# A change to a kernel

A Trainium2 kernel in raw Bass. Each change is traced through the code before it is run; then its result is given, and at the end why.

## The inputs

From the reference program:

~~~python
kernel_name = 'mk_seq_postln_d2_jaxref_r8_f668f7'
~~~

The reference program's inputs, by name, type and shape:

~~~text
L0_attn_inp: float32 [16, 256, 128]
L0_attn_W_in: float32 [128, 512]
L0_attn_conv_w: float32 [4, 1, 256]
L0_attn_conv_b: float32 [256]
L0_attn_W_x: float32 [256, 32]
L0_attn_W_dt: float32 [256, 256]
L0_attn_b_dt: float32 [256]
L0_attn_W_out: float32 [256, 128]
L0_attn_A: float32 [256, 16]
L0_attn_D: float32 [256]
L0_ffn_w_gate: float32 [352, 128]
L0_ffn_w_up: float32 [352, 128]
L0_ffn_w_down: float32 [128, 352]
L1_attn_Wq: float32 [128, 128]
L1_attn_Wk: float32 [128, 128]
L1_attn_Wv: float32 [128, 128]
L1_attn_Wo: float32 [128, 128]
L1_attn_lambda_q1: float32 [8]
L1_attn_lambda_k1: float32 [8]
L1_attn_lambda_q2: float32 [8]
L1_attn_lambda_k2: float32 [8]
L1_attn_ln_w: float32 [16]
L1_attn_ln_b: float32 [16]
L1_ffn_k0: bool [256, 512]
L1_ffn_k1: bool [512, 512]
L1_ffn_k2: bool [512, 128]
L1_ffn_s0: float32 []
L1_ffn_s1: float32 []
L1_ffn_s2: float32 []
~~~

## The kernel

This version passes the check below. Parts that the changes do not touch are left out, as marked.

~~~python
import math
from contextlib import ExitStack
import concourse.bass as bass
from concourse import mybir
ALU = mybir.AluOpType
ACT = mybir.ActivationFunctionType
AX = mybir.AxisListType
F32 = mybir.dt.float32
BF16 = mybir.dt.bfloat16
I32 = mybir.dt.int32
U8 = mybir.dt.uint8
P = 128
BATCH, SEQ, DM = 16, 256, 128
TILES = BATCH * SEQ // P
# ... lines 15 to 33 left out
ATT_COLS, ATT_N = layout([
    ("wqkv", 3 * DM), ("wo", DM), ("cos", 2 * DM), ("sin", 2 * DM), ("lam", 32), ("lnwc", 1), ("lnbc", 1),
# ... lines 36 to 41 left out
def wait(eng, sem, value):
    if not (isinstance(value, int) and value <= 0):
        eng.wait_ge(sem, value)
def min_group(a, b):
    return min(a, b) if isinstance(a, int) else a
# ... lines 47 to 109 left out
def mamba_phase(nc, k):
# ... lines 111 to 117 left out
    with ctx:
# ... lines 119 to 134 left out
        xT = sb("xT", [P, 2, SEQ + 3])
# ... lines 136 to 167 left out
        xT_ready = sem("xT_ready")
# ... lines 169 to 217 left out
        def _(dve):
# ... lines 219 to 264 left out
            nc.vector.memset(xT[:], 0.0).then_inc(zeros_ready, 1)
# ... lines 266 to 309 left out
        def _(act):
            def took_xT(m):
                act.wait_ge(x_turned, m + 1)
                nc.scalar.activation(xT[:, :, 1:SEQ + 1], pp[0][:].rearrange("p (a b) -> p a b", a=2),
                                     ACT.Copy).then_inc(xT_ready, 1)
            def took_z(m, c):
                act.wait_ge(z_done, CH * m + c + 1)
                nc.scalar.activation(zraw[:, c], pp[c][:], ACT.Copy).then_inc(z_took, 1)
# ... lines 318 to 328 left out
            def took_bc(m):
                act.wait_ge(bc_done, m + 1)
                wait(act, bc_out, 16 * m)
                nc.scalar.activation(bcs[:], pp[0][0:2 * NS, :], ACT.Copy).then_inc(bc_took, 1)
# ... lines 333 to 347 left out
            def decays(n, i):
# ... lines 349 to 353 left out
                if before[0] >= 0 and not POOL_C[before[1]]:
                    act.wait_ge(hcd_ready, on_dve(before[0], before[1] + 1))
                    nc.scalar.activation(dA[g % RA][:, :, 0:1], zero[:], ACT.Copy)
# ... lines 357 to 386 left out
            nc.scalar.activation(wz[:], pp[1][:, DI:2 * DI], ACT.Copy).then_inc(wz_ready, 1)
# ... lines 388 to 444 left out
        def _(pe):
            def mm(out, lhsT, rhs, start=True, stop=True):
                return nc.tensor.matmul(out, lhsT, rhs, start=start, stop=stop)
# ... lines 448 to 452 left out
            def conv(m, c):
                pe.wait_ge(xT_ready, m + 1)
                wait(pe, z_took, CH * m)
                for t in range(TAPS):
                    last = mm(pp[c][:], wk[:, t, P * c:P * c + P], xT[:, :, t:t + SEQ], t == 0, t == TAPS - 1)
                last.then_inc(conv_done, 1)
            def z_proj(m, c):
# ... lines 460 to 464 left out
                mm(pp[c][:], wz[:, P * c:P * c + P], xT[:, :, 1:SEQ + 1]).then_inc(z_done, 1)
            def bc_proj(m):
                pe.wait_ge(u_ready, CH * m + CH)
                for c in range(CH):
                    last = mm(pp[0][0:2 * NS, :], w_x[:, 2 * NS * c:2 * NS * c + 2 * NS], u[:, m % 2, c],
                              c == 0, c == CH - 1)
                last.then_inc(bc_done, 1)
            def dt_proj(m, mc):
                if mc:
                    pe.wait_ge(bc_took, m + 1)
                for c in range(CH):
                    last = mm(pp[1 - mc][:], w_dt[:, DI * c + P * mc:DI * c + P * mc + P], u[:, m % 2, c],
                              c == 0, c == CH - 1)
                last.then_inc(dt_done, 1)
            def accumulate(n, i):
# ... lines 480 to 487 left out
                if i in (SKIP_AT, SKIP_AT + 1):
                    mm(yac[c][:], diag[:, c], u[:, n % 2, c], False, False)
                mm(yac[c][:], ident, hC[:, g % RH], s == 0, s == NS - 1).then_inc(acc_done, 1)
            def project_out(m):
                pe.wait_ge(y_step, CH * m + CH)
                pe.wait_ge(sp_step, 7 * min(m + 2, GROUPS - 1) + 2)
                for j in range(GT):
                    for c in range(CH):
                        last = mm(pp[1][:, P * j:P * j + P], yg[:, c, P * j:P * j + P],
# ... lines 497 to 520 left out
            mm(pp[1][:], center[:], w_in).then_inc(wcent_done, 1)
# ... lines 522 to 536 left out
def ffn_phase(nc, k):
# ... lines 538 to 540 left out
    with ctx:
# ... lines 542 to 587 left out
        def has(n, lag):
            return not isinstance(n, int) or 0 <= n + lag < GROUPS
        block = ctx.enter_context(nc.Block())
        @block.sync
        def _(sp):
# ... lines 593 to 603 left out
            for slot in range(ATT_RING):
                sp.dma_start(k.vx[:, slot].rearrange("p t h c -> p t (h c)"),
# ... lines 606 to 659 left out
        def _(act):
            for n, dst in enumerate((wgT, wuT)):
                act.wait_ge(w_turned, n + 1)
                nc.scalar.activation(dst[:], (gp[0], up[0])[n][:, 0:HID], ACT.Copy).then_inc(w_copied, 1)
            act.wait_ge(w_turned, 3)
            for c, (_, rows) in enumerate(HC):
                last = nc.scalar.activation(wdT[0:rows, c, :], tx[0:rows, P * c:P * c + P], ACT.Copy)
# ... lines 667 to 670 left out
            def body(n):
# ... lines 672 to 687 left out
                if has(n, -1):
                    for j in range(GT):
# ... lines 690 to 693 left out
                        nc.scalar.activation(hqT[:, j % 2, 0:full], src[:, 0:full], ACT.Copy)
                        rows = HC[-1][1]
                        nc.scalar.activation(hqT[0:rows, j % 2, full], src[0:rows, full], ACT.Copy).then_inc(h_copied, 1)
                if has(n, 1):
                    act.wait_ge(x_turned, n + 2)
                    wait(act, up_ready, GT * (n + 1))
                    nc.scalar.activation(xqT[:], tx[:], ACT.Copy).then_inc(x_copied, 1)
# ... lines 701 to 757 left out
def attention_phase(nc, k):
    NH, HD, MAPS, VW = HEADS, 8, 2 * HEADS, 16
    TS = SEQ // P
# ... lines 761 to 768 left out
    with ctx:
# ... lines 770 to 780 left out
        wqkv, wo = col("wqkv"), col("wo")
# ... lines 782 to 785 left out
        neg_lam = sb("neg_lam", [P, 1])
        wo_w = sb("wo_w", [P, DM])
        lnb = sb("lnb", [P, P])
        xin = sb("xin", [P, TS, P])
        xT = sb("xT", [P, SEQ])
        qkv = sb("qkv", [P, 2, TS, 3 * P])
        rc = sb("rc", [P, TS, 2 * P])
        rs = sb("rs", [P, TS, 2 * P])
        rot = sb("rot", [P, TS, 2 * P])
        qkT = sb("qkT", [P, 2 * SEQ])
        part = sb("part", [P, 3, 2, SEQ], BF16)
        res = sb("res", [P, 2 * SEQ])
        nm = sb("nm", [P, 2, TS, MAPS])
        nmr = sb("nmr", [P, 2, TS, MAPS])
        nmp = sb("nmp", [P, TS, 8, MAPS], BF16)
        nmT = sb("nmT", [3 * MAPS, SEQ], BF16)
        pT = sb("pT", [P, NH, 2, TS, SEQ])
        pvT = sb("pvT", [P, HG, 2 * SEQ])
        rec = sb("rec", [P, HG, TS * GM])
        av = sb("av", [P, TS, HG, 2, GH * VW])
        o = sb("o", [P, TS * NH, VW])
        osq = sb("osq", [P, TS * NH, VW])
        ms = sb("ms", [P, TS * NH])
        eps = sb("eps", [P, TS * NH])
        ms_eps = sb("ms_eps", [P, TS * NH])
        rms = sb("rms", [P, TS * NH])
        on = sb("on", [P, TS, P])
        oT = sb("oT", [P, SEQ])
        r = sb("r", [P, TS, P])
        stats = sb("stats", [P, TS, 6])
        mv = sb("mv", [P, TS, 2])
        veps = sb("veps", [P, TS])
        rstd = sb("rstd", [P, TS])
        nmean = sb("nmean", [P, TS])
        shift = sb("shift", [P, TS])
        neg_one = sb("neg_one", [P, TS])
        scaled = sb("scaled", [P, TS, P])
        s1 = [ps(f"s1{i}", [P, 2, SEQ]) for i in range(2)]
        s2 = [ps(f"s2{i}", [P, TS, SEQ]) for i in range(2)]
        pv = [ps(f"pv{g}", [P, 2, SEQ]) for g in range(HG)]
        ma = ps("ma", [P, 512])
        mb = ps("mb", [P, 512])
        const_ready = sem("const_ready")
        eps_ready = sem("eps_ready")
        lam_chain = sem("lam_chain")
        x_ready = sem("x_ready")
        x_turned = sem("x_turned")
        xT_ready = sem("xT_ready")
        qkv_done = sem("qkv_done")
        qkv_ready = sem("qkv_ready")
        rope = sem("rope")
        v_ready = sem("v_ready")
        qk_turned = sem("qk_turned")
        split_a = sem("split_a")
        split_p = sem("split_p")
        parts_out = sem("parts_out")
        q_in = sem("q_in")
        s1_ready = sem("s1_ready")
        max_ready = sem("max_ready")
        nm_chain = sem("nm_chain")
        nm_turned = sem("nm_turned")
        nmT_ready = sem("nmT_ready")
        nm_in = sem("nm_in")
        s2_ready = sem("s2_ready")
        exp_ready = sem("exp_ready")
        pv_done = sem("pv_done")
        pv_copied = sem("pv_copied")
        pv_turned = sem("pv_turned")
        left = sem("left")
        o_ready = sem("o_ready")
        osq_ready = sem("osq_ready")
        ms_ready = sem("ms_ready")
        rms_chain = sem("rms_chain")
        on_ready = sem("on_ready")
        o_turned = sem("o_turned")
        oT_ready = sem("oT_ready")
        out_done = sem("out_done")
        r_ready = sem("r_ready")
        stat_chain = sem("stat_chain")
        rstd_ready = sem("rstd_ready")
# ... lines 866 to 872 stand in the diff
            with eng.Fori(0, (LAST + 1 - FIRST) // RING) as i:
                for d in range(RING):
                    body(RING * i + d + FIRST, (d + FIRST) % RING)
            for n in range(LAST + 1, BATCH + 3):
                body(n, n % RING)
        def has(n, lag):
            return not isinstance(n, int) or 0 <= n + lag < BATCH
        block = ctx.enter_context(nc.Block())
        @block.sync
        def _(sp):
            def body(n, slot):
                m, s = n + 3, (slot + 3) % RING
                if has(n, 3):
                    sp.wait_ge(split_p, 2 * m + 2)
                    for i in range(2):
                        sp.dma_start(k.parts[i].rearrange("a p t -> p a t"), part[:, :, i, :]).then_inc(parts_out, 16)
                if has(n, 1):
                    sp.wait_ge(nmT_ready, n + 2)
                    for a in range(3):
                        sp.dma_start(qs[MROW + a:MROW + a + 1, (slot + 1) % RING],
                                     nmT[MAPS * a:MAPS * a + MAPS, :]).then_inc(nm_in, 16)
                if has(n, 3):
                    sp.wait_ge(parts_out, 32 * m + 32)
                    q3 = k.parts[0].rearrange("a (d m) t -> (a d) (m t)", m=MAPS)
                    k3 = k.parts[1].rearrange("a (d m) t -> d a (m t)", m=MAPS)
                    sp.dma_start(qs[0:ROWS, s].rearrange("r m t -> r (m t)"),
                                 q3.unsqueeze(1).broadcast_to([3 * HD, 3, MAPS * SEQ])).then_inc(q_in, 16)
                    for a in range(3):
                        sp.dma_start(ks[24 * a:24 * a + 24, s].rearrange("r m t -> r (m t)"), k3).then_inc(q_in, 16)
            blocks(sp, body)
        @block.vector
        def _(dve):
            nc.vector.memset(nmp[:], 0.0).then_inc(const_ready, 1)
            nc.vector.memset(lnb[:], 1.0 - LAM0).then_inc(const_ready, 1)
            dve.wait_ge(k.aprm_loaded, 16)
            lam = col("lam").rearrange("p (a d) -> p a d", a=4)
            nc.vector.tensor_tensor(lam4[:], lam[:, 0:4:2, :], lam[:, 1:4:2, :], ALU.mult).then_inc(lam_chain, 1)
            dve.wait_ge(lam_chain, 1)
            nc.vector.tensor_reduce(lam2[:], lam4[:], AX.X, ALU.add).then_inc(lam_chain, 1)
            nc.vector.tensor_scalar(wo_w[:], wo, col("lnwc"), 1.0 - LAM0, ALU.mult, ALU.mult).then_inc(const_ready, 1)
            dve.wait_ge(const_ready, 2)
            nc.vector.tensor_scalar(lnb[:], lnb[:], col("lnbc"), None, ALU.mult).then_inc(const_ready, 1)
            dve.wait_ge(lam_chain, 3)
            nc.vector.scalar_tensor_tensor(out=neg_lam[:], in0=lam2[:, 0:1], scalar=-1.0, in1=lam2[:, 1:2],
                                           op0=ALU.mult, op1=ALU.add).then_inc(lam_chain, 1)
            dve.wait_ge(lam_chain, 4)
            nc.vector.tensor_scalar(neg_lam[:], neg_lam[:], -LAM0, None, ALU.add).then_inc(lam_chain, 1)
            dve.wait_ge(lam_chain, 5)
            dve.wait_ge(const_ready, 4)
            def row_max(m, slot, i):
                q, pair = divmod(i, MAPS // 2)
                dve.wait_ge(s1_ready, MAPS * m + i + 1)
                if i == 0:
                    wait(dve, nm_chain, 5 * (m - 1))
                nc.vector.tensor_reduce(nm[:, slot % 2, q, 2 * pair:2 * pair + 2], s1[i % 2][:], AX.X, ALU.max,
                                        negate=True).then_inc(max_ready, 1)
            def split_max(m, slot, step):
                b = 5 * m
                src = nm[:, slot % 2]
                if step == 0:
                    dve.wait_ge(max_ready, MAPS * m + MAPS)
                    wait(dve, nm_turned, m)
                    nc.vector.tensor_copy(nmp[:, :, 0], src).then_inc(nm_chain, 1)
                    dve.wait_ge(nm_chain, b + 1)
                    nc.vector.tensor_tensor(nmr[:, 0], src, nmp[:, :, 0], ALU.subtract).then_inc(nm_chain, 1)
                else:
                    dve.wait_ge(nm_chain, b + 2)
                    nc.vector.tensor_copy(nmp[:, :, 1], nmr[:, 0]).then_inc(nm_chain, 1)
                    dve.wait_ge(nm_chain, b + 3)
                    nc.vector.tensor_tensor(nmr[:, 1], nmr[:, 0], nmp[:, :, 1], ALU.subtract).then_inc(nm_chain, 1)
                    dve.wait_ge(nm_chain, b + 4)
                    nc.vector.tensor_copy(nmp[:, :, 2], nmr[:, 1]).then_inc(nm_chain, 1)
            def leave(m, g):
                dve.wait_ge(pv_turned, HG * m + g + 1)
                src = pv[g][:].rearrange("p e t -> p (e t)").rearrange("p (a b) -> p a b", b=32)
                nc.vector.reciprocal(rec[:, g], src[:, :, VW]).then_inc(left, 1)
                dve.wait_ge(left, 4 * m + 2 * g + 1)
                nc.vector.tensor_tensor(av[:, :, g].rearrange("p q e (j v) -> p q (e j) v", v=VW),
                                        src[:, :, 0:VW].rearrange("p (q a) v -> p q a v", q=TS),
                                        rec[:, g].rearrange("p (q a) -> p q a", q=TS).unsqueeze(3).broadcast_to(
                                            [P, TS, GM, VW]), ALU.mult).then_inc(left, 1)
            def difference(m):
                dve.wait_ge(left, 4 * m + 4)
                wait(dve, osq_ready, m)
                pairs = av[:].rearrange("p q g e v -> p (q g) e v")
                nc.vector.scalar_tensor_tensor(out=o[:].rearrange("p (a j) v -> p a (j v)", j=GH), in0=pairs[:, :, 1],
                                               scalar=neg_lam[:, 0:1], in1=pairs[:, :, 0],
                                               op0=ALU.mult, op1=ALU.add).then_inc(o_ready, 1)
            def mean_square(m):
                dve.wait_ge(osq_ready, m + 1)
                wait(dve, rms_chain, 2 * m)
                nc.vector.tensor_reduce(ms[:], osq[:], AX.X, ALU.add).then_inc(ms_ready, 1)
            def head_norm(m):
                dve.wait_ge(rms_chain, 2 * m + 2)
                wait(dve, o_turned, m)
                nc.vector.tensor_tensor(on[:].rearrange("p q (h v) -> p (q h) v", v=VW), o[:],
                                        rms[:].unsqueeze(2).broadcast_to([P, TS * NH, VW]), ALU.mult).then_inc(on_ready, 1)
            def residual(m):
                wait(dve, norm_chain, m)
                dve.wait_ge(out_done, m + 1)
                nc.vector.tensor_tensor(r[:], k.x_all[:, bass.ds(TS * m, TS), :],
                                        ma[:, 0:SEQ].rearrange("p (a b) -> p a b", a=TS), ALU.add).then_inc(r_ready, 1)
                dve.wait_ge(r_ready, m + 1)
                layer_norm_stats(dve, nc, r, stats, mv, veps, stat_chain, 3 * m)
                nc.vector.tensor_scalar(veps[:], mv[:, :, 1], LN_EPS, None, ALU.add).then_inc(stat_chain, 1)
            def body(n, slot):
                for u in range(MAPS):
                    if u >= DELAY and has(n, 2):
                        row_max(n + 2, slot + 2, u - DELAY)
                    if u < DELAY and has(n, 1):
# ... lines 983 to 995 stand in the diff
                    if u == 15 and has(n, -2):
                        residual(n - 2)
            blocks(dve, body)
        @block.gpsimd
        def _(pool):
            nc.gpsimd.memset(eps[:], 1e-8).then_inc(eps_ready, 1)
            nc.gpsimd.memset(neg_one[:], -1.0).then_inc(eps_ready, 1)
            pool.wait_ge(eps_ready, 2)
            pool.wait_ge(k.const_loaded, 16 * k.const_loads)
            pool.wait_ge(k.aprm_loaded, 16)
            def copy_x(m):
                nc.gpsimd.tensor_copy(xin[:], k.x_all[:, bass.ds(TS * m, TS), :]).then_inc(x_ready, 1)
            def rotate(m, s):
                b = 4 * m
                qk = qkv[:, s % 2, :, 0:2 * P]
                pool.wait_ge(qkv_ready, 2 * m + 2)
                for t in range(TS):
                    last = nc.gpsimd.tensor_tensor(rc[:, t].rearrange("p (a c) -> p a c", a=2),
                                                   qk[:, t].rearrange("p (a c) -> p a c", a=2),
                                                   cos[:, t].unsqueeze(1).broadcast_to([P, 2, P]), ALU.mult)
                last.then_inc(rope, 1)
                for h in range(2):
                    for t in range(TS):
                        dst = rs[:, t].rearrange("p (a two c) -> p a two c", two=2, c=MAPS)[:, :, h]
                        src = qk[:, t].rearrange("p (a two c) -> p a two c", two=2, c=MAPS)[:, :, 1 - h]
                        fac = sin[:, t].rearrange("p (a two c) -> p a two c", two=2, c=MAPS)[:, :, h]
                        for z in range(2):
                            last = nc.gpsimd.tensor_tensor(dst[:, 4 * z:4 * z + 4], src[:, 4 * z:4 * z + 4], fac, ALU.mult)
                    last.then_inc(rope, 1)
                pool.wait_ge(rope, b + 3)
                wait(pool, qk_turned, m)
                nc.gpsimd.tensor_tensor(rot[:], rc[:], rs[:], ALU.add).then_inc(rope, 1)
            def values(m, s):
                for t in range(TS):
                    last = nc.gpsimd.tensor_copy(vx[:, s, t, :, 0:VW],
                                                 qkv[:, s % 2, t, 2 * P:3 * P].rearrange("p (h v) -> p h v", v=VW))
                last.then_inc(v_ready, 1)
            def residual_high(m):
                pool.wait_ge(split_a, 3 * m + 2)
                nc.gpsimd.tensor_tensor(res[:], qkT[:], part[:, 0].rearrange("p a t -> p (a t)"),
                                        ALU.subtract).then_inc(split_p, 1)
            def residual_middle(m):
# ... lines 1038 to 1043 stand in the diff
            def normalize(m):
                pool.wait_ge(stat_chain, 3 * m + 3)
                nc.gpsimd.tensor_tensor(rstd[:], veps[:], k.neg_half[:, 0:TS], ALU.pow).then_inc(norm_step, 1)
                nc.gpsimd.tensor_tensor(nmean[:], mv[:, :, 0], neg_one[:], ALU.mult).then_inc(norm_step, 1)
                pool.wait_ge(norm_step, 4 * m + 2)
                nc.gpsimd.tensor_tensor(shift[:], nmean[:], rstd[:], ALU.mult).then_inc(norm_step, 1)
                nc.gpsimd.tensor_tensor(scaled[:], r[:], rstd[:].unsqueeze(2).broadcast_to([P, TS, P]),
                                        ALU.mult).then_inc(norm_step, 1)
                pool.wait_ge(norm_step, 4 * m + 4)
                nc.gpsimd.tensor_tensor(k.x_all[:, bass.ds(TS * m, TS), :], scaled[:],
                                        shift[:].unsqueeze(2).broadcast_to([P, TS, P]), ALU.add).then_inc(norm_chain, 1)
            def body(n, slot):
                if has(n, -3):
                    normalize(n - 3)
                if has(n, 3):
                    residual_high(n + 3)
                    residual_middle(n + 3)
                    values(n + 3, (slot + 3) % RING)
                elif has(n, 5):
                    wait(pool, x_turned, n + 5)
                if has(n, 5):
                    copy_x(n + 5)
                if has(n, 4):
                    rotate(n + 4, slot)
                if has(n, -1):
                    m = n - 1
                    pool.wait_ge(ms_ready, m + 1)
                    nc.gpsimd.tensor_tensor(ms_eps[:], ms[:], eps[:], ALU.add).then_inc(rms_chain, 1)
                    pool.wait_ge(rms_chain, 2 * m + 1)
                    wait(pool, on_ready, m)
                    nc.gpsimd.tensor_tensor(rms[:], ms_eps[:], k.neg_half[:, 0:TS * NH], ALU.pow).then_inc(rms_chain, 1)
            blocks(pool, body)
            pool.wait_ge(norm_chain, BATCH)
        @block.scalar
        def _(act):
            act.wait_ge(lam_chain, 2)
            nc.scalar.activation(lam2[:], lam2[:], ACT.Exp).then_inc(lam_chain, 1)
            def copy_sums(m, g):
                act.wait_ge(pv_done, HG * m + g + 1)
                wait(act, pv_turned, HG * (m - 1) + g + 1)
                nc.scalar.activation(pvT[:, g], pv[g][:].rearrange("p e t -> p (e t)"), ACT.Copy).then_inc(pv_copied, 1)
            def body(n, slot):
                for u in range(MAPS):
                    if has(n, 0):
                        i = MAPS * n + u
                        act.wait_ge(s2_ready, i + 1)
# ... lines 1090 to 1124 stand in the diff
                    if u == 11 and has(n, -1):
                        m = n - 1
                        act.wait_ge(o_ready, m + 1)
                        wait(act, ms_ready, m)
                        nc.scalar.activation(osq[:], o[:], ACT.Square, scale=VW ** -0.5).then_inc(osq_ready, 1)
                    if u == 13 and has(n, 0):
                        copy_sums(n, 0)
            blocks(act, body)
        @block.tensor
        def _(pe):
            ident = k.ident[:]
            pe.wait_ge(k.identb_loaded, 16)
            pe.wait_ge(const_ready, 4)
            pe.wait_ge(k.const_loaded, 16 * k.const_loads)
            pe.wait_ge(k.aprm_loaded, 16)
            def mm(out, lhsT, rhs, start=True, stop=True):
                return nc.tensor.matmul(out, lhsT, rhs, start=start, stop=stop)
            def scores(n, slot, u):
                i = MAPS * n + u
                wait(pe, exp_ready, i - 1)
                for t in range(TS):
                    last = mm(s2[u % 2][:, t], ks[0:KROWS, slot, u, P * t:P * t + P], qs[0:KROWS, slot, u])
                last.then_inc(s2_ready, 1)
            def maxima(m, s, i):
                q, pair = divmod(i, MAPS // 2)
                if i == 0:
                    pe.wait_ge(q_in, 64 * (m + 1))
                wait(pe, max_ready, MAPS * m + i - 1)
                for e in range(2):
                    c = 2 * pair + e
                    last = mm(s1[i % 2][:, e], qs[0:ROWS, s % RING, c, P * q:P * q + P], ks[0:ROWS, s % RING, c])
                last.then_inc(s1_ready, 1)
            def weighted(m, s, g, t):
                if t == 0:
                    pe.wait_ge(exp_ready, MAPS * m + GM * (g + 1))
                    if g == 0:
                        pe.wait_ge(v_ready, m + 1)
                    wait(pe, left, 4 * (m - 1) + 2 * g + 2)
                for j in range(GH):
                    last = mm(pv[g][32 * j:32 * j + 32], vx[:, s, t, GH * g + j], pT[:, GH * g + j, :, t],
                              t == 0, t == TS - 1)
                if t == TS - 1:
                    last.then_inc(pv_done, 1)
            def turn_sums(m, g):
                pe.wait_ge(pv_copied, HG * m + g + 1)
                dst = pv[g][:].rearrange("p e t -> p (e t)")
                for q in range(TS):
                    for e in range(2):
                        at = SEQ * q + P * e
                        last = nc.tensor.transpose(dst[:, at:at + P], pvT[:, g, SEQ * e + P * q:SEQ * e + P * q + P], ident)
                last.then_inc(pv_turned, 1)
            def body(n, slot):
                for u in range(MAPS):
                    if has(n, 0):
                        if u == 0:
                            pe.wait_ge(nm_in, 48 * (n + 1))
                        scores(n, slot, u)
                    if u >= DELAY and has(n, 2):
                        maxima(n + 2, slot + 2, u - DELAY)
                    if u < DELAY and has(n, 1):
                        maxima(n + 1, slot + 1, MAPS - DELAY + u)
                    if u == 0 and has(n, 3):
                        m = n + 3
                        pe.wait_ge(rope, 4 * m + 4)
                        wait(pe, oT_ready, min_group(n - 2, BATCH))
                        for a in range(2):
                            for t in range(TS):
                                at = SEQ * a + P * t
                                last = nc.tensor.transpose(mb[:, at:at + P], rot[:, t, P * a:P * a + P], ident)
# ... lines 1194 to 1227 stand in the diff
                        for t in range(TS):
                            last = nc.tensor.transpose(mb[:, P * t:P * t + P], on[:, t], ident)
                        last.then_inc(o_turned, 1)
                    if u in (10, 11) and has(n, 0):
                        weighted(n, slot, 0, u - 10)
                    if u in (12, 13) and has(n, -2):
                        t = u - 12
                        if t == 0:
                            pe.wait_ge(oT_ready, n - 1)
                            wait(pe, qkv_ready, min_group(2 * (n + 5), 2 * BATCH))
                            wait(pe, nmT_ready, min_group(n + 2, BATCH))
                            wait(pe, r_ready, n - 2)
                        mm(ma[:, P * t:P * t + P], lnb[:], wo, True, False)
                        last = mm(ma[:, P * t:P * t + P], oT[:, P * t:P * t + P], wo_w[:], False, True)
                        if t == TS - 1:
                            last.then_inc(out_done, 1)
                    if u == 14 and has(n, 0):
                        turn_sums(n, 0)
            blocks(pe, body)
def mlp_phase(nc, k, out):
    F = 512
    FC = F // P
    ctx = ExitStack()
    with ctx:
        def sb(name, shape, dt=F32):
            return ctx.enter_context(nc.sbuf_tensor("b_" + name, shape, dt))
        def ps(name, shape, dt=F32):
            return ctx.enter_context(nc.psum_tensor("b_" + name, shape, dt))
        def sem(name):
            return ctx.enter_context(nc.semaphore("b_" + name))
        class Split:
            def __init__(self, name, chunks, ring, slots):
                self.chunks, self.ring = chunks, ring
                self.full = sb(name + "_full", [P, ring, GTOK])
                self.rest = sb(name + "_rest", [P, ring, GTOK])
                self.parts = sb(name + "_parts", [P, slots, chunks, 3, GTOK], BF16)
                self.full_ready, self.high_ready, self.rest_ready, self.middle_ready, self.low_ready = (
                    sem(f"{name}_{x}") for x in ("full", "high", "rest", "middle", "low"))
        kb, scl = k.kb, k.scl
        scl2 = sb("scl2", [P, 2])
        w01 = sb("w01", [P, (1 + FC) * F + FC * DM], BF16)
        w0b = sb("w0b", [P, F], BF16)
        w0, w1 = w01[:, 0:F], w01[:, F:(1 + FC) * F]
        w2 = w01[:, (1 + FC) * F:]
        xin = sb("xin", [P, GT, P])
        X, H1, H2 = Split("x", 1, 1, 2), Split("h1", FC, 2, 2), Split("h2", FC, 2, 2)
        r = sb("r", [P, GT, DM])
        stats = sb("stats", [P, GT, 6])
        mv = sb("mv", [P, GT, 2])
        veps = sb("veps", [P, GT])
        rstd = sb("rstd", [P, GT])
        hp = [ps(f"hp{i}", [P, GTOK]) for i in range(4)]
        gp = [ps(f"gp{i}", [P, GTOK]) for i in range(2)]
        tp = ps("tp", [P, GTOK])
        op = ps("op", [P, GT, DM])
        w_ready = sem("w_ready")
        x_ready = sem("x_ready")
        x_turned = sem("x_turned")
        h1_done = sem("h1_done")
        h2_done = sem("h2_done")
        out_done = sem("out_done")
        r_ready = sem("r_ready")
        stat_chain = sem("stat_chain")
        rstd_ready = sem("rstd_ready")
        norm_chain = sem("norm_chain")
        stored = sem("stored")
        TILES_OF_BLOCK = ([(H1, 1, 0), (H1, 1, 1), (H2, 0, 0), (X, 2, 0), (H1, 1, 2), (H1, 1, 3)]
                          + [(H2, 0, f) for f in range(1, FC)])
        def blocks(eng, body):
            for n in range(-2, 2):
                body(n, n % 2)
            with eng.Fori(0, (GROUPS - 4) // 2) as i:
                body(2 * i + 2, 0)
                body(2 * i + 3, 1)
            for n in range(GROUPS - 2, GROUPS + 2):
                body(n, n % 2)
        def has(n, lag):
            return not isinstance(n, int) or 0 <= n + lag < GROUPS
        def late(n, p, i, lag):
            i -= lag
# ... lines 1308 to 1393 left out
        def _(act):
            act.wait_ge(w_ready, 3)
            def high(tile):
# ... lines 1397 to 1403 left out
                elif s is X:
                    act.wait_ge(x_turned, m + 1)
                    wait(act, X.rest_ready, m)
                    nc.scalar.activation(full_tile(X, c), tp[:], ACT.Copy).then_inc(X.full_ready, 1)
# ... lines 1408 to 1411 left out
                nc.scalar.activation(part_tile(s, p, c, 0), full_tile(s, c), ACT.Copy).then_inc(s.high_ready, 1)
            def middle(tile):
                s, m, p, c, at = tile
                act.wait_ge(s.rest_ready, at + 1)
                nc.scalar.activation(part_tile(s, p, c, 1), rest_tile(s, c), ACT.Copy).then_inc(s.middle_ready, 1)
# ... lines 1417 to 1426 left out
        def _(pe):
            pe.wait_ge(w_ready, 4)
            ident = k.ident[:]
            def mm(out, lhsT, rhs, start=True, stop=True):
                return nc.tensor.matmul(out, lhsT, rhs, start=start, stop=stop)
            def layer1(m, p, chunks):
                pe.wait_ge(X.low_ready, m + 1)
                for f in chunks:
                    wait(pe, H1.full_ready, FC * m + f - 1)
                    for a in range(3):
                        last = mm(gp[f % 2][:], w0[:, P * f:P * f + P], part_tile(X, p, 0, a), a == 0, a == 2)
                    last.then_inc(h1_done, 1)
            def layer2(n, p, f):
# ... lines 1440 to 1442 left out
                for c in range(FC):
                    for a in range(3):
                        last = mm(hp[f][:], w1[:, F * c + P * f:F * c + P * f + P], part_tile(H1, p, c, a),
                                  c == 0 and a == 0, c == FC - 1 and a == 2)
                last.then_inc(h2_done, 1)
            def layer3(m, p):
                pe.wait_ge(H2.low_ready, FC * m + FC)
                wait(pe, r_ready, m)
                for j in range(GT):
                    for c in range(FC):
                        for a in range(3):
                            last = mm(op[:, j], part_tile(H2, p, c, a)[:, P * j:P * j + P], w2[:, DM * c:DM * c + DM],
# ... lines 1455 to 1497 left out
        k.parts = nc.dram_tensor("parts", [2, 3, P, SEQ], BF16, kind="Internal").ap()
# ... lines 1499 to 1525 left out
def kernel(**inputs):
# ... lines 1527 to 1566 left out
    ablocks = {
        "wqkv": np.concatenate([by_dim(i[a + "Wq"]), by_dim(i[a + "Wk"]), i[a + "Wv"].T], axis=1),
# ... lines 1569 to 1593 left out
    out = nc.dram_tensor("out", (BATCH, SEQ, DM), F32, kind="ExternalOutput").ap()
# ... lines 1595 to 1597 left out
~~~

## The check

Each version is built for the chip and then run in the instruction-level simulator with its race detector on. The run must end, and the outputs must be finite and agree with the reference within bounds. A version can fail by a data race, a semaphore race, a deadlock, NaN or inf, wrong values, a read of memory that it has not written, or a refusal by the build. The simulator fills memory that was never written with NaN and refuses most reads of bytes that still belong to an earlier tile. The race detector takes semaphore waits and drains, with what follows from them, as order. Queue order serves between TensorE's matmuls and transposes, except in the row-tile case below; on another engine it does not order a compute instruction's write after an earlier compute instruction's read, whatever the distance. It also counts as data races, when nothing orders them, two engines on one PSUM bank and 32-partition quadrant, reads included; two matmuls from different row tiles of one tiling mode into one bank and quadrant; and two Pool instructions in which different Q7 cores both read or both write the same 16 partitions, the cores being counted from each operand's start partition. A wait on an engine's compute instruction covers its earlier compute instructions. Most reads of SBUF or PSUM bytes last written under another tensor's name are refused, padding included.

## Change 1, to the kernel above

~~~diff
--- before.py
+++ after.py
@@ -866,7 +866,7 @@
         norm_step = sem("norm_step")
         norm_chain = sem("norm_chain")
         FIRST, LAST = 3, BATCH - 6
-        DELAY = 2
+        DELAY = 3
         def blocks(eng, body):
             for n in range(-5, FIRST):
                 body(n, n % RING)
@@ -983,13 +983,13 @@
                         row_max(n + 1, slot + 1, MAPS - DELAY + u)
                     if u == 1 and has(n, -1):
                         leave(n - 1, 0)
-                    if u in (2, 3) and has(n, 1):
-                        split_max(n + 1, slot + 1, u - 2)
-                    if u == 4 and has(n, -2):
+                    if u in (3, 4) and has(n, 1):
+                        split_max(n + 1, slot + 1, u - 3)
+                    if u == 5 and has(n, -2):
                         head_norm(n - 2)
-                    if u == 6 and has(n, -1):
+                    if u == 8 and has(n, -1):
                         leave(n - 1, 1)
-                    if u == 7 and has(n, -1):
+                    if u == 9 and has(n, -1):
                         difference(n - 1)
                     if u == 13 and has(n, -1):
                         mean_square(n - 1)
@@ -1038,6 +1038,7 @@
                 pool.wait_ge(split_a, 3 * m + 3)
                 pool.wait_ge(split_p, 2 * m + 1)
                 wait(pool, pv_done, HG * (m - 3))
+                wait(pool, q_in, 64 * m)
                 wait(pool, x_turned, min_group(m + 2, BATCH))
                 nc.gpsimd.tensor_tensor(part[:, 2].rearrange("p a t -> p (a t)"), res[:],
                                         part[:, 1].rearrange("p a t -> p (a t)"), ALU.subtract).then_inc(split_p, 1)
@@ -1090,35 +1091,35 @@
                         if u % GM == 0:
                             wait(act, pv_done, HG * (n - 1) + u // GM + 1)
                         nc.scalar.activation(pT[:, u // 2, u % 2], s2[u % 2][:], ACT.Exp, scale=float(HD) ** -0.25).then_inc(exp_ready, 1)
-                    if u == 1 and has(n, 3):
+                    if u == 0 and has(n, 3):
                         m = n + 3
                         act.wait_ge(qk_turned, m + 1)
                         wait(act, parts_out, 32 * m)
                         wait(act, split_p, 2 * m)
                         nc.scalar.activation(qkT[:], mb[:], ACT.Copy).then_inc(split_a, 1)
-                    if u == 2 and has(n, 3):
+                    if u == 1 and has(n, 3):
                         nc.scalar.activation(part[:, 0].rearrange("p a t -> p (a t)"), mb[:], ACT.Copy).then_inc(split_a, 1)
-                    if u == 3 and has(n, 4):
+                    if u == 2 and has(n, 4):
                         act.wait_ge(x_turned, n + 5)
                         wait(act, qkv_done, 2 * (n + 4))
                         nc.scalar.activation(xT[:], ma[:, 0:SEQ], ACT.Copy).then_inc(xT_ready, 1)
-                    if u == 4 and has(n, -1):
+                    if u == 3 and has(n, -1):
                         copy_sums(n - 1, 1)
-                    if u == 5 and has(n, 3):
+                    if u == 4 and has(n, 3):
                         act.wait_ge(split_p, 2 * (n + 3) + 1)
                         nc.scalar.activation(part[:, 1].rearrange("p a t -> p (a t)"), res[:], ACT.Copy).then_inc(split_a, 1)
-                    if u == 6 and has(n, 1):
+                    if u in (5, 6) and has(n, 4):
+                        m = n + 4
+                        t = u - 5
+                        act.wait_ge(qkv_done, 2 * m + t + 1)
+                        wait(act, v_ready, m - 1)
+                        nc.scalar.activation(qkv[:, slot % 2, t], (mb, ma)[t][:, 0:3 * P], ACT.Copy).then_inc(qkv_ready, 1)
+                    if u == 8 and has(n, 1):
                         m = n + 1
                         act.wait_ge(nm_turned, m + 1)
                         wait(act, nm_in, 48 * m)
                         nc.scalar.activation(nmT[:], ma[:].bitcast(BF16)[0:3 * MAPS, 0:SEQ], ACT.Copy).then_inc(nmT_ready, 1)
-                    if u in (7, 9) and has(n, 4):
-                        m = n + 4
-                        t = (u - 7) // 2
-                        act.wait_ge(qkv_done, 2 * m + t + 1)
-                        wait(act, v_ready, m - 1)
-                        nc.scalar.activation(qkv[:, slot % 2, t], (mb, ma)[t][:, 0:3 * P], ACT.Copy).then_inc(qkv_ready, 1)
-                    if u == 10 and has(n, -2):
+                    if u == 9 and has(n, -2):
                         act.wait_ge(o_turned, n - 1)
                         wait(act, out_done, n - 2)
                         nc.scalar.activation(oT[:], mb[:, 0:SEQ], ACT.Copy).then_inc(oT_ready, 1)
@@ -1194,34 +1195,32 @@
                         last.then_inc(qk_turned, 1)
                     if u in (1, 2) and has(n, -1):
                         weighted(n - 1, (slot - 1) % RING, 1, u - 1)
-                    if u == 2 and has(n, 4):
+                    if u == 1 and has(n, 4):
                         m = n + 4
                         pe.wait_ge(x_ready, m + 1)
                         wait(pe, r_ready, n - 2)
                         for t in range(TS):
                             last = nc.tensor.transpose(ma[:, P * t:P * t + P], xin[:, t], ident)
                         last.then_inc(x_turned, 1)
-                    if u == 5 and has(n, 1):
+                    if u in (4, 5) and has(n, 4):
+                        m = n + 4
+                        t = u - 4
+                        if t == 0:
+                            pe.wait_ge(xT_ready, m + 1)
+                            wait(pe, split_a, 3 * (n + 3) + 2)
+                        mm((mb, ma)[t][:, 0:3 * P], xT[:, P * t:P * t + P], wqkv).then_inc(qkv_done, 1)
+                    if u == 6 and has(n, -1):
+                        turn_sums(n - 1, 1)
+                    if u == 7 and has(n, 1):
                         pe.wait_ge(nm_chain, 5 * (n + 1) + 5)
-                        wait(pe, xT_ready, min_group(n + 5, BATCH))
+                        wait(pe, qkv_ready, min_group(2 * (n + 5), 2 * BATCH))
                         wait(pe, r_ready, n - 2)
                         mt = ma[:].bitcast(BF16)
                         for t in range(TS):
                             last = nc.tensor.transpose(mt[:, P * t:P * t + P],
                                                        nmp[:, t].rearrange("p a m -> p (a m)"), k.identb[:])
                         last.then_inc(nm_turned, 1)
-                    if u == 5 and has(n, -1):
-                        turn_sums(n - 1, 1)
-                    if u in (6, 8) and has(n, 4):
-                        m = n + 4
-                        t = (u - 6) // 2
-                        if t == 0:
-                            pe.wait_ge(xT_ready, m + 1)
-                            wait(pe, split_a, 3 * (n + 3) + 2)
-                        else:
-                            wait(pe, nmT_ready, n + 2)
-                        mm((mb, ma)[t][:, 0:3 * P], xT[:, P * t:P * t + P], wqkv).then_inc(qkv_done, 1)
-                    if u == 9 and has(n, -2):
+                    if u == 8 and has(n, -2):
                         pe.wait_ge(on_ready, n - 1)
                         wait(pe, qkv_ready, min_group(2 * (n + 4) + 1, 2 * BATCH))
                         wait(pe, split_a, min_group(3 * (n + 3) + 2, 3 * BATCH))
~~~

### Trace

1. Hunks in order.
 a. `DELAY = 2` to 3: `row_max`/`maxima` run one `u` later (s1 banks, `s1_ready`, `max_ready`).
 b. DVE: `split_max` at u=3,4; `head_norm` at 5; `leave(n-1, 1)` at 8; `difference` at 9 (nm, nmp, o, av, pv[1]).
 c. Pool: new `wait(pool, q_in, 64 * m)` in `residual_middle`.
 d. ACT: qkT at u=0, part0 at 1, xT at 2, `copy_sums(n-1, 1)` at 3, part1 at 4, qkv copies at 5,6, nmT at 8, oT at 9 (banks ma, mb, pv[1]).
 e. PE: x transposes at u=1, qkv matmuls at 4,5, `turn_sums(n-1, 1)` at 6, nm transposes at 7 (now waiting `qkv_ready`), o transposes at 8. The `nmT_ready` wait before the ma qkv matmul goes away.

2. Constants. HEADS gives MAPS=16 (`u == 15` is the last, `pairs` and loops agree); GM=8, GH=4, HG=2, TS=2. FIRST=3, LAST=10, and the slot of m=n+3 is `(slot + 3) % RING`. The RING definition is left out. Ring reuse is tested in step 9 as if RING were 4, which is the tightest case that the three-ahead fill allows.

3. DELAY. In body n, u=3..15 serve `maxima(n+2, 0..12)` and u=0..2 serve `maxima(n+1, 13..15)`; `row_max` uses the same split. Block 0: i=0..12 in body -2, 13..15 in body -1, so each i occurs once and in order. PE's `max_ready, MAPS * m + i - 1` asks for the row maximum two back, which is the last reader of s1[i % 2]. At i=0 it asks for 16m-1, so row_max(m-1, 14), DVE u=1 of the same body. Every s1 bank reuse stays ordered.

4. nm on DVE. At u=3 row_max(n+2, 0) comes first and waits `nm_chain` 5(n+1), which finishes split_max(n), the last reader of nm parity n%2. Then split_max(n+1) waits `max_ready` 16(n+1)+16; the last of those, i=15, ran at u=2. Does the already issued row_max(n+2, 0) falsify that count? It can only raise it to 16(n+2)+1, after the sixteen, since one engine increments in queue order. Closed. nmp is guarded by `wait(dve, nm_turned, m)`; nmr follows on the chain waits.

5. head_norm reads o at u=5, difference writes o at u=9. Queue order does not order a write after a read on DVE. `dve.wait_ge(left, 4 * m + 4)` is met only by leave(n-1, 1) at u=8, later than head_norm in the queue, and a wait covers earlier instructions of that engine. ACT's read of o is under `osq_ready`. Closed.

6. Bank ma in body n, in order: x transposes (PE u1), xT copy (ACT u2), qkv t=1 (PE u5), its copy (ACT u6), nm transposes (PE u7), nmT copy (ACT u8), output matmuls (PE u12,13), residual read (DVE u15).
 - qkv t=1 after xT copy: `xT_ready, m + 1` at t=0.
 - nm after both qkv copies: `qkv_ready` 2(n+5), clamped to 32.
 - output after nmT: `nmT_ready` n+2, clamped to 16; also r_ready.
 - next x transposes after residual: body n+1 waits r_ready n-1, which residual(n-2) sets.
 The Trainium skill makes any two engines on one PSUM bank and quadrant a collision, reads included, so the early bodies matter.

7. Early bodies for ma. In body 0 no residual exists, `r_ready` is -2 and skipped, yet body -1's last reader was the nmT copy of block 0. Does x transposing at u=1 overtake it? At u=0 PE executes `pe.wait_ge(nm_in, 48 * (n + 1))` = 48; SP issued those DMAs only after `nmT_ready` 1. So ordered; the same holds in bodies 1 and 2. Bodies -3 to -1 have an ACT qkv t=1 read as last or near-last use: PE u=0 waits rope 4(n+4), and rotate(n+3) waited `qkv_ready, 2 * m + 2`. Body -3: rope 4, from rotate(0), after qkv_ready 2. Closed. Tail: no x transposes after n=11; nm in bodies 12 to 14 has qkv_ready 32 and r_ready n-2.

8. Bank mb: rot transposes (PE u0), two ACT reads (u0, u1), qkv t=0 (PE u4, `split_a` 3(n+3)+2), copy (ACT u5), o transposes (PE u8, `qkv_ready` 2(n+4)+1 and split_a), oT copy (ACT u9). The next body's rot transposes wait `oT_ready` (n+1)-2 = n-1, matching oT of block n-2; in early bodies the rope wait covers the qkv copy. Body 12: split_a 47 with 48 as total; body 13: clamped to 48. Successive o transposes in the tail are separated by the oT_ready wait at u=12. Closed.

9. DRAM `k.parts` and the new wait. SP overwrites parts for m after `split_p` 2m+2; the q_in DMAs of m-1 read them. The Trainium skill says DMAs on one queue are unordered without a completion wait. Each m adds 16 + 3·16 = 64, so 64m means all through m-1. Without it, x_turned at u=1 now precedes maxima at u=3 and would no longer carry that order; the wait supplies it. m=0 is skipped; m=1 waits 64. Can m's own DMAs contribute early? They need split_p 2m+2, which follows this wait, so no. PE's 64(m+1) is likewise unmixed. Slot reuse: pv_done 2(m-3)=2n covers scores and weighted sums of n-1, before qs, ks and vx are refilled.

10. SBUF reuse. xT write waits qkv_done 2(n+4). qkv parity waits `v_ready, m - 1`, after values(n+2) and the earlier rotate(n+2) on Pool. qkT waits split_p 2m and parts_out 32m; part1 waits split_p 2m+1; res is rewritten after split_a 3m+2, itself after split_p 2m. xin: copy_x(n+5) follows x_turned n+5. nmT waits nm_in 48m; oT waits out_done n-2. All hold.

11. pv. copy_sums(n-1, 1) at ACT u3 waits pv_done 2n, from PE u2. turn_sums at PE u6 waits pv_copied 2n; leave at DVE u8 waits pv_turned 2n; weighted(n, 1) in body n+1 waits left 4(n-1)+4. Ordered; pvT is guarded by pv_turned.

12. Cycles? Body n chains: PE u0 rot → ACT u0, u1 → PE u4. PE u1 → ACT u2 → PE u4 → ACT u5; PE u5 → ACT u6 → PE u7 → ACT u8. DVE u4 → PE u7. DVE u5 → PE u8 → ACT u9 → PE u12. PE u6 → DVE u8, u9 → ACT u11 → DVE u13. Scores lag exp by two, so PE u7 needs only exp 5, and ACT u6 needs scores 6.
 ACT u4 needs residual_high(n+3), fed by ACT u1; Pool's preceding work needs DVE body n-1 and ACT body n-1. Pool's q_in wait needs SP body n-1, which needs ACT u8 of body n-1. No edge returns to a later body. In body -3 Pool's q_in wait is skipped; in body -2 it needs SP body -3, which has no nm step. No cycle.

13. Weighing. No new operand, name or allocation appears, so space and legality are untouched. The riskiest access is the x transposing into ma at u=1 over the nmT copy in bodies 0 to 2; `pe.wait_ge(nm_in, 48 * (n + 1))` orders it. The other is parts reuse, closed by the added q_in wait. No fault was found; the forecast is a pass.

Verdict before the run: it passes the check (chance of passing: 91 in 100).

### Result

The version passed the check. It also gave the right result on a Trainium2 chip.

## Why change 1 passed

A near version failed with a data race:

~~~text
RaceCondition: Single-core race (core 0)
WRITE(parts) without proper synchronization with prior op READ(parts) that updates a_q_in to 16, but this WRITE only waited on a_q_in >= 0. Both are SDMA packets (numbered per (queue, engine) ring, over the whole run, in the order their producers registered them): prior is packets on HWDGE queue of SP (qSPDynamicHW) engines 0,1,2,3,4,5,6,7,8,9,10,11 (#89 on engine 0); current is packets on HWDGE queue of SP (qSPDynamicHW) engines 0,1,2,3,4,5,6,7,8,9,10,11,12,13,14,15 (#93 on engine 0): the two DMAs spray these bytes over their engines differently (or the simulator does not know which engine mo [cut]
[cut]
~~~

From that version to this one:

~~~diff
--- before.py
+++ after.py
@@ -1039,4 +1039,5 @@
                 pool.wait_ge(split_p, 2 * m + 1)
                 wait(pool, pv_done, HG * (m - 3))
+                wait(pool, q_in, 64 * m)
                 wait(pool, x_turned, min_group(m + 2, BATCH))
                 nc.gpsimd.tensor_tensor(part[:, 2].rearrange("p a t -> p (a t)"), res[:],
~~~

The place most likely to break was DRAM `k.parts`. SP writes it for block m after `split_p` reaches 2m+2, while the `q_in` DMAs of block m-1 read it. A DMA skill page states the rule: DMAs on one queue are not ordered, and only the full completion count shows that the data has moved.

The line that keeps it right is `wait(pool, q_in, 64 * m)` in `residual_middle`. It precedes the second `split_p` increment of block m, and SP waits for that increment before writing. Each block adds 16 + 3·16 = 64 to `q_in`, so 64m means that every read through block m-1 has finished.

The near version lacks only this line. Its message names a WRITE(parts) against a prior READ(parts) that updates `a_q_in` to 16, with the write having waited on `a_q_in >= 0`: likely block 1's write against block 0's first `q3` read.

Before the change, the x transposes came at PE u=2, after `maxima(n+2, 0)` at u=2 with its `q_in` wait of 64(n+3). `wait(pool, x_turned, ...)` with m+2 = n+5 therefore carried 64m for m=n+3. The change starts `maxima` at u=3 and moves the transposes to u=1, so that order is lost.

The trace in hindsight. Step 9 decided it: it found that `x_turned` at u=1 no longer carries the order and that the added wait supplies it; the near version's message confirms this. Step 12's "PE u7 needs only exp 5" holds with 5 read as the index u: `scores` at u=7 waits `exp_ready` i-1 = 16n+6, which takes the exps of u=0 to 5; no cycle follows. Step 2's RING of 4 is a guess, as that definition is left out; step 9's slot argument leans on it. The pass settles, for the simulator, the doubts over bank ma in the early bodies and over cycles; the chip run gave the right result too.

To carry over. When an instruction whose semaphore serves as a guard moves ahead of a wait in its engine's queue, check which order that semaphore used to carry for others, DRAM scratch read and written by DMAs included.
